# Transformer decoder layer with self-attention, cross-attention, feed-forward and gating

A Trainium2 kernel in raw Bass, and a series of changes to it. Each change is traced through the code, then its result is given.

The kernel handles 8 batches of 100 tokens of width 512, held as feature tiles in two halves of four batches. Most large operands are split into a high part, which Activation copies into a float32r tile, and a low part, which is the raw value minus the high part; each product of a weight chunk and an operand chunk is then three matmuls accumulated in one PSUM bank. Units run in the sequence `ORDER`, and counts on `gemm_done`, `act_evac`, `dve_evac`, `w_high` and `w_low` order the Tensor, Activation and Vector queues. SP loads weights and context batches into the single raw buffers `WR`, `ctR` and `cnR`, and reuses each one when a low-part semaphore shows that the previous contents were consumed. Cross-attention is a loop over batches pipelined across the queues, with two buffers for `ctH` and `ctL` and one for `cnH` and `cnL`.

## The inputs

The reference program's inputs, by name, type and shape:

~~~text
x: float32 [8, 100, 512]
ctx_1024: float32 [8, 722, 512]
L0_xattn_in_proj_w: float32 [1536, 512]
L0_xattn_in_proj_b: float32 [1536]
L0_xattn_out_proj_w: float32 [512, 512]
L0_xattn_out_proj_b: float32 [512]
L0_xattn_wq: float32 [512, 512]
L0_xattn_bq: float32 [512]
L0_xattn_wk: float32 [512, 512]
L0_xattn_bk: float32 [512]
L0_xattn_wv: float32 [512, 512]
L0_xattn_bv: float32 [512]
L0_xattn_w1: float32 [2048, 512]
L0_xattn_b1: float32 [2048]
L0_xattn_w2: float32 [512, 2048]
L0_xattn_b2: float32 [512]
L0_xattn_g1: float32 [512]
L0_xattn_be1: float32 [512]
L0_xattn_g2: float32 [512]
L0_xattn_be2: float32 [512]
L0_xattn_g3: float32 [512]
L0_xattn_be3: float32 [512]
L0_ffn_Wg: float32 [512, 8]
L0_ffn_w1: float32 [512, 2048]
L0_ffn_w2: float32 [2048, 512]
~~~

## The kernel

This version passes the check below. Parts that the changes do not touch are left out, as marked.

~~~python
from contextlib import ExitStack
import concourse.bass as bass
from concourse import mybir
F32 = mybir.dt.float32
F32R = mybir.dt.float32r
ALU = mybir.AluOpType
ACT = mybir.ActivationFunctionType
AX = mybir.AxisListType
P = 128
B, T, D = 8, 100, 512
M = 722
FF = 2048
NE = 8
N = B * T
HALF = N // 2
HB = B // 2
KC = D // P
MC = (M + P - 1) // P
MH = M // 2
MW = MH + 1
ML = M - (MC - 1) * P
NF = FF // D
EPS = 1e-5
F32_EPS = 1.1920928955078125e-07
SCALE = 1.0 / float(D) ** 0.5
U_Q, U_K, U_V, U_O, U_CQ, U_CK, U_CV = range(7)
U_F = 7
U_M = U_F + 2 * NF
NU = U_M + 2 * NF
KINDS = (["fp32", "fp32", "split", "residual", "split", "split_nobias", "residual"]
         + ["relu_bias", "down_residual"] + ["relu_bias", "down_add"] * (NF - 1)
         + ["relu", "down_first"] + ["relu", "down_add"] * (NF - 1))
ORDER = ([(U_Q, 0), (U_K, 0), (U_Q, 1), (U_K, 1), (U_V, 0), (U_O, 0), (U_V, 1), (U_O, 1)]
# ... lines 34 to 43 left out
                  (_down[1], 0), (_down[1], 1)]
        for _j in range(2, NF):
            ORDER += [(_up[_j], 0), (_up[_j], 1), (_down[_j], 0), (_down[_j], 1)]
POS = {nh: i for i, nh in enumerate(ORDER)}
LAST = {n: max(POS[n, 0], POS[n, 1]) for n in range(NU)}
SLOT = [n % 2 if n < U_F + 2 else [2, 1, 0][(n - U_F - 2) % 3] for n in range(NU)]
BEFORE = {n: max((m for m in range(n) if SLOT[m] == SLOT[n]), default=None) for n in range(NU)}
SPLIT_AT = {LAST[BEFORE[n]] + 1 + (n == U_F): n for n in range(2, NU) if BEFORE[n] is not None}
SPLIT_AT.update({0: 1, POS[U_F + 1, 0]: U_F + 2})
assert len(SPLIT_AT) == NU - 1
assert all(POS[n, 0] > at for at, n in SPLIT_AT.items())
C_BQ, C_BK, C_BV, C_BO, C_CBQ, C_CBK, C_CBV, C_B1 = 0, 4, 8, 12, 16, 20, 24, 28
C_B2, C_G1, C_E1, C_G2, C_E2, C_WG = 44, 48, 52, 56, 60, 64
C_ALL = C_WG + KC * NE
def act_writes(n):
    return KINDS[n] in ("fp32", "split", "split_nobias", "relu_bias", "relu")
def dve_writes(n):
    return KINDS[n] != "fp32"
def gemm_count(n, h, e):
    return KC * POS[n, h] + e + 1
def act_count(n, h, e):
    return KC * sum(act_writes(m) for m, _ in ORDER[:POS[n, h]]) + e + 1
def dve_count(n, h, e):
    return KC * sum(dve_writes(m) for m, _ in ORDER[:POS[n, h]]) + e + 1
def frees_on_act(n):
    return KINDS[n] in ("fp32", "relu_bias")
def build(nc, x, ctxt, ctxn, wts, consts, g3, be3, out):
    with ExitStack() as ctx:
        def sem(name):
            return ctx.enter_context(nc.semaphore(name))
# ... lines 74 to 82 left out
        HS = KC * HALF * 4
        def halves(name, region, dt=F32R, start=0, step=2 * HS):
            return [sb(name + str(h), region, start + step * h, [P, KC, HALF], dt) for h in range(2)]
        XH = halves("XH", "X")
        XL = halves("XL", "X", start=HS)
        XS = halves("XS", "X", F32)
        XT = halves("XT", "X", F32, HS)
# ... lines 90 to 92 left out
        AH = halves("AH", "R1")
        AL = halves("AL", "R1", start=HS)
        AT = halves("AT", "R1", F32, HS)
        QH = halves("QH", "R2")
        QL = halves("QL", "R2", start=HS)
        acc = halves("acc", "R2", F32, step=HS)
        tok = sb("tok", "R3", 0, [T, B, D])
        CTS = KC * 724 * 4
# ... lines 101 to 119 left out
        WH = [sb("WH%d" % i, r, o, [P, KC, D], F32R) for i, (r, o) in enumerate(wat)]
        WL = [sb("WL%d" % i, r, o + 8192, [P, KC, D], F32R) for i, (r, o) in enumerate(wat)]
        WR = sb("WR", "W", 32768, [P, KC, D])
# ... lines 123 to 152 left out
        ps = ctx.enter_context(nc.psum_tensor("ps", [P, 8, 512], F32))
# ... lines 154 to 160 left out
        gb_loaded = sem("gb_loaded")
        stored = sem("stored")
        pool_init = sem("pool_init")
        pads_set = sem("pads_set")
        pool_step = sem("pool_step")
        rstd_ready = sem("rstd_ready")
        xres_ready = sem("xres_ready")
        w_high = sem("w_high")
        w_low = sem("w_low")
        ct_high, ct_low = sem("ct_high"), sem("ct_low")
        cn_high, cn_low = sem("cn_high"), sem("cn_low")
        small_high, small_low = sem("small_high"), sem("small_low")
        gemm_done = sem("gemm_done")
        act_evac, dve_evac = sem("act_evac"), sem("dve_evac")
        dve_step = sem("dve_step")
        stats_ready = sem("stats_ready")
        nmr_ready = sem("nmr_ready")
        tok_ready = sem("tok_ready")
        to_tok = sem("to_tok")
        to_feat = sem("to_feat")
        x_high, x_ready = sem("x_high"), sem("x_ready")
# ... lines 182 to 188 left out
        c_att_sb = sem("c_att_sb")
        c_attT, c_attT_high, c_attT_low = sem("c_attT"), sem("c_attT_high"), sem("c_attT_low")
        g_rows, g_rows_sb, g_cols, g_shift = sem("g_rows"), sem("g_rows_sb"), sem("g_cols"), sem("g_shift")
        g_exp, g_weight = sem("g_exp"), sem("g_weight")
        out_ready = sem("out_ready")
        def half(t, h, k):
            return t[h][:, k, :]
        def tokens(t, b):
            return t[b // HB][:, :, b % HB * T:(b % HB + 1) * T]
        def bank(n, h, e):
            return e % 2 if (n, h) == (U_CV, 0) else e
        def raw(ap):
            return ap.bitcast(F32)
        operand = {}
        for n in range(NU):
            operand[n] = (XH, XL)
        operand[U_V] = operand[U_CK] = (QH, QL)
        operand[U_O] = operand[U_CV] = (AH, AL)
        for j in range(NF):
            operand[U_F + 2 * j + 1] = operand[U_M + 2 * j + 1] = (AH, AL)
        def wait_operand(eng, n, h, k):
            if n in (U_Q, U_K):
                eng.wait_ge(x_ready, KC * h + k + 1)
            elif n == U_V:
                eng.wait_ge(s_att_low, KC * h + k + 1)
            elif n in (U_O, U_CK):
                eng.wait_ge(dve_evac, dve_count(n - 1, h, k))
            elif n == U_CQ:
                eng.wait_ge(x_ready, 8 + KC * h + k + 1)
            elif n == U_CV:
                eng.wait_ge(c_attT_low, HB * (h + 1))
            elif n >= U_F and (n - U_F) % 2:
                eng.wait_ge(dve_evac, dve_count(n - 1, h, k))
            elif n < U_M:
                eng.wait_ge(x_ready, 16 + KC * h + k + 1)
            else:
                eng.wait_ge(x_ready, 24 + KC * h + k + 1)
        block = ctx.enter_context(nc.Block())
        @block.sync
        def _(sp):
# ... lines 229 to 232 left out
            load_x(1)
            sp.dma_start(cst[:, :], consts).then_inc(consts_loaded, 16)
            sp.dma_start(WR[:, 0:2, :], wts[0, :, 0:2, :]).then_inc(w0_loaded, 16)
            sp.dma_start(WR[:, 2:KC, :], wts[0, :, 2:KC, :]).then_inc(weights_loaded, 16)
            load_x(2)
            load_x(3)
            def load_weights(n):
                sp.wait_ge(w_low, KC * n)
                sp.dma_start(WR[:, :, :], wts[n]).then_inc(weights_loaded, 16)
            def load_ct(b):
                for i in range(2):
                    if b >= 1:
                        sp.wait_ge(ct_low, 2 * (b - 1) + i + 1)
                    sp.dma_start(ctR[:, 2 * i:2 * i + 2, :],
                                 ctxt[b, 2 * P * i:2 * P * (i + 1), :].rearrange("(k p) m -> p k m", p=P)
                                 ).then_inc(ct_loaded[i], 16)
            def load_cn(b):
                for i in range(3):
                    if b >= 1:
                        sp.wait_ge(cn_low, 3 * (b - 1) + i + 1)
                    if b == 0 and i == 2:
                        sp.wait_ge(pads_set, 1)
                    full = 2 if i < 2 else 1
                    sp.dma_start(cnR[:, 2 * i:2 * i + full, :],
                                 ctxn[b, 2 * P * i:2 * P * i + full * P, :].rearrange("(c p) d -> p c d", p=P)
                                 ).then_inc(cn_loaded[i], 16)
                    if i == 2:
                        sp.dma_start(cnR[0:ML, MC - 1, :], ctxn[b, (MC - 1) * P:M, :]).then_inc(cn_loaded[i], 16)
            load_ct(0)
            load_weights(1)
# ... lines 263 to 273 left out
            for b in range(B):
                if b + 2 < B:
                    load_cn(b + 2)
                if b + 4 < B:
                    load_ct(b + 4)
            sp.wait_ge(c_attT, B)
            sp.dma_start(tok[:, :, :], x.rearrange("b t d -> t b d")).then_inc(xres_loaded, 16)
            sp.dma_start(g3b[:, :], g3.partition_broadcast(P)).then_inc(gb_loaded, 16)
            sp.dma_start(be3b[:, :], be3.partition_broadcast(P)).then_inc(gb_loaded, 16)
            for n in range(U_F + 1, NU):
                load_weights(n)
            for b in range(B):
                sp.wait_ge(out_ready, b + 1)
                sp.dma_start(out[b], outb[:, b, :]).then_inc(stored, 16)
            sp.wait_ge(stored, 16 * B)
        @block.gpsimd
        def _(pool):
            pool.memset(ident[:, :], 0.0).then_inc(pool_step, 1)
            pool.wait_ge(pool_step, 1)
            pool.affine_select(out=ident[:, :], in_=ident[:, :], compare_op=ALU.not_equal, fill=1.0, base=0,
                               pattern=[[-1, P]], channel_multiplier=1).then_inc(pool_step, 1)
            pool.memset(nhalf[:, :], -0.5)
            pool.memset(ones2[:, :], 1.0)
            pool.wait_ge(pool_step, 2)
            pool.tensor_tensor(fold[:, :], ident[0:2 * NE, 0:NE], ident[0:2 * NE, NE:2 * NE],
                               ALU.add).then_inc(pool_init, 1)
            pool.memset(cnR[:, MC - 1, :], 0.0).then_inc(pads_set, 1)
            for t in (ctH[0], ctL[0]):
                pool.memset(t[:, :, M:724].bitcast(F32), 0.0).then_inc(pads_set, 1)
            def inverse_deviation(i, h):
                pool.wait_ge(stats_ready, i + 1)
                if i >= 1:
                    pool.wait_ge(rstd_ready, i)
                pool.tensor_scalar(veps[:, :], mv[:, HB * h:HB * (h + 1), 1], EPS, None,
                                   ALU.add).then_inc(pool_step, 1)
                pool.wait_ge(pool_step, i + 3)
                pool.tensor_tensor(rstd[:, HB * h:HB * (h + 1)], veps[:, :], nhalf[:, :],
                                   ALU.pow).then_inc(rstd_ready, 1)
            for i in range(4):
                inverse_deviation(i, i % 2)
            pool.wait_ge(gemm_done, gemm_count(U_CK, 0, KC - 1))
            pool.wait_ge(c_row, 1)
            for t in (ctH[1], ctL[1]):
                pool.memset(t[:, :, M:724].bitcast(F32), 0.0).then_inc(pads_set, 1)
            pool.memset(prob[0][:, M:MC * P], 0.0).then_inc(pads_set, 1)
            pool.wait_ge(gemm_done, gemm_count(U_CK, 1, KC - 1))
            pool.memset(prob[1][:, M:MC * P], 0.0).then_inc(pads_set, 1)
            for i in range(4, 6):
                inverse_deviation(i, i % 2)
            pool.wait_ge(xres_loaded, 16)
            pool.wait_ge(gb_loaded, 32)
            for b in range(B):
                pool.tensor_tensor(tok[:, b, :], tok[:, b, :], be3b[0:T, :], ALU.add).then_inc(xres_ready, 1)
            for i in range(6, 10):
                inverse_deviation(i, (i - 6) // 2)
        @block.tensor
        def _(pe):
            def unit(n, h, groups=range(KC)):
                at = POS[n, h]
                mh, ml = operand[n]
                for e in groups:
                    pn, ph = ORDER[at - 1]
                    if n == U_V and h == 0:
                        pe.wait_ge(s_att_low, e + 1)
                    elif n == U_O and h == 0:
                        pe.wait_ge(s_att_low, KC + e + 1)
                    elif (n, h) == (U_CV, 0) and e >= 2:
                        pe.wait_ge(dve_evac, dve_count(n, h, e - 2))
                    elif (n, h) == (U_CV, 1):
                        if e < 2:
                            pe.wait_ge(dve_evac, dve_count(U_CV, 0, e + 2))
                        elif e == 2:
                            pe.wait_ge(c_att_sb, B)
                        else:
                            pe.wait_ge(c_attT_low, B)
                    elif at >= 1:
                        if frees_on_act(pn):
                            pe.wait_ge(act_evac, act_count(pn, ph, e))
                        else:
                            pe.wait_ge(dve_evac, dve_count(pn, ph, e))
                    dst = ps[:, bank(n, h, e), 0:HALF]
                    for k in range(KC):
                        if e == 0:
                            wait_operand(pe, n, h, k)
                        if e == 0 and h == 0:
                            pe.wait_ge(w_low, KC * n + k + 1)
                        wh = WH[SLOT[n]][:, k, e * P:(e + 1) * P]
                        wl = WL[SLOT[n]][:, k, e * P:(e + 1) * P]
                        pe.matmul(dst, wh, half(mh, h, k), start=(k == 0), stop=False)
                        pe.matmul(dst, wh, half(ml, h, k), start=False, stop=False)
                        mm = pe.matmul(dst, wl, half(mh, h, k), start=False, stop=(k == KC - 1))
                    mm.then_inc(gemm_done, 1)
            def to_features(i, h, tiles):
                pe.wait_ge(tok_ready, 8 * i + HB * (h + 1))
                if i == 0 and h == 1:
                    pe.wait_ge(x_ready, KC)
                for k in range(KC):
                    for j in range(HB):
                        mm = pe.transpose(ps[:, 4 + k, j * T:(j + 1) * T], tiles[:, j, k * P:(k + 1) * P],
                                          ident[0:T, 0:T])
                    mm.then_inc(to_feat, 1)
            def to_tokens(i, h, n, src):
                pe.wait_ge(dve_evac, dve_count(n, h, KC - 1))
                for j in range(HB):
                    if i == 2 and h == 0:
                        pe.wait_ge(*((c_exp, B) if j < 2 else (c_probT_low, B)))
                    elif i == 4 and h == 1:
                        pe.wait_ge(out_ready, j + 1)
                    elif h == 1:
                        pe.wait_ge(x_ready, 8 * i + j + 1)
                    else:
                        pe.wait_ge(x_ready, 8 * min(i, 4))
                    for k in range(KC):
                        mm = pe.transpose(ps[0:T, 4 + j, k * P:(k + 1) * P], src[h][:, k, j * T:(j + 1) * T],
                                          ident[:, :])
                    mm.then_inc(to_tok, 1)
            def self_scores(h):
                pe.wait_ge(act_evac, act_count(U_K, h, KC - 1))
                pe.wait_ge(x_ready, 2 * KC)
                for j in range(HB):
                    cols = slice(j * T, (j + 1) * T)
                    for k in range(KC):
                        mm = pe.matmul(ps[0:T, 4 + h, cols], qT[h][:, k, cols], kT[h][:, k, cols],
                                       start=(k == 0), stop=(k == KC - 1))
                mm.then_inc(s_scores, 1)
            def self_prob_transpose(h):
                pe.wait_ge(s_norm, h + 1)
                for j in range(HB):
                    mm = pe.transpose(ps[0:T, 6 + h, j * T:(j + 1) * T], sprob[h][:, j, :], ident[0:T, 0:T])
                mm.then_inc(s_probT, 1)
            def self_attend(h):
                pe.wait_ge(s_probT_sb, h + 1)
                for k in range(KC):
                    if h == 0:
                        pe.wait_ge(act_evac, act_count(U_K, 1, k))
                    else:
                        pe.wait_ge(dve_evac, dve_count(U_V, 0, k))
                    for j in range(HB):
                        mm = pe.matmul(ps[:, k, j * T:(j + 1) * T], tok[:, HB * h + j, k * P:(k + 1) * P],
                                       sprobT[h][:, j, :], start=True, stop=True)
                    mm.then_inc(s_att, 1)
            def key_bias_rows(h):
                pe.wait_ge(dve_evac, dve_count(U_CQ, h, KC - 1))
                pe.wait_ge(small_low, 1)
                pe.wait_ge(x_ready, 16)
                for k in range(KC):
                    pe.matmul(ps[0:2, 6 + h, 0:HALF], bkS[:, k, :], half(QH, h, k), start=(k == 0), stop=False)
                    mm = pe.matmul(ps[0:2, 6 + h, 0:HALF], bkS[:, k, :], half(QL, h, k), start=False,
                                   stop=(k == KC - 1))
                mm.then_inc(c_row, 1)
            def key_bias_columns():
                pe.wait_ge(c_row_sb, 2)
                for b in range(B):
                    mm = pe.matmul(ps[0:T, 6, b:b + 1], crow[:, b * T:(b + 1) * T], ones2[:, :],
                                   start=True, stop=True)
                mm.then_inc(c_col, 1)
            def cross_scores(b):
                if b % HB == 0:
                    pe.wait_ge(dve_evac, dve_count(U_CK, b // HB, KC - 1))
                if b == 0:
                    pe.wait_ge(x_ready, 16)
                if b >= 1:
                    pe.wait_ge(c_exp, b)
                pe.wait_ge(pads_set, 3 if b == 0 else 5)
                qh, ql = tokens(AH, b), tokens(AL, b)
                for k in range(KC):
                    pe.wait_ge(ct_low, 2 * b + k // 2 + 1)
                    for i in range(2):
# ... lines 442 to 446 left out
                        mm = pe.matmul(dst, ql[:, k, :], ch, start=False, stop=(k == KC - 1))
                mm.then_inc(c_scores, 1)
            def cross_prob_transpose(b):
                pe.wait_ge(c_exp, b + 1)
                pe.wait_ge(pads_set, 6 if b == 0 else 7)
                if b == 0:
                    pe.wait_ge(c_col_sb, 1)
                if b >= 1:
                    pe.wait_ge(c_probT_low, b)
                for c in range(MC):
                    mm = pe.transpose(ps[:, 6 + c // 3, (c % 3) * T:(c % 3 + 1) * T],
                                      prob[b % 2][:, c * P:(c + 1) * P], ident[0:T, 0:T])
                mm.then_inc(c_probT, 1)
            def cross_attend(b):
                pe.wait_ge(c_probT_low, b + 1)
                if b == 0:
                    pe.wait_ge(dve_evac, dve_count(U_CK, 1, 2))
                else:
                    pe.wait_ge(c_att_sb, b)
                for c in range(MC):
                    pe.wait_ge(cn_low, 3 * b + c // 2 + 1)
                    ph, pl = ptH[b % 2][:, c * T:(c + 1) * T], ptL[b % 2][:, c * T:(c + 1) * T]
                    pe.matmul(ps[0:T, 2, :], ph, cnH[:, c, :], start=(c == 0), stop=False)
                    pe.matmul(ps[0:T, 2, :], ph, cnL[:, c, :], start=False, stop=False)
                    pe.matmul(ps[0:T, 2, :], pl, cnH[:, c, :], start=False,
                              stop=(c == MC - 1)).then_inc(c_chunk, 1)
            def cross_attend_transpose(b):
                pe.wait_ge(c_att_sb, b + 1)
                if b == 0:
                    pe.wait_ge(dve_evac, dve_count(U_CK, 1, 3))
                else:
                    pe.wait_ge(c_attT_low, b)
                for k in range(KC):
                    mm = pe.transpose(ps[:, 3, k * T:(k + 1) * T], utok[:, b % 2, k * P:(k + 1) * P],
                                      ident[0:T, 0:T])
                mm.then_inc(c_attT, 1)
            def gate_rows(h):
                pe.wait_ge(x_ready, 32)
                for k in range(KC):
                    pe.matmul(ps[0:2 * NE, 4 + h, 0:HALF], wgS[:, k, :], half(XH, h, k), start=(k == 0), stop=False)
                    mm = pe.matmul(ps[0:2 * NE, 4 + h, 0:HALF], wgS[:, k, :], half(XL, h, k), start=False,
                                   stop=(k == KC - 1))
                mm.then_inc(g_rows, 1)
            def gate_columns():
                pe.wait_ge(g_rows_sb, 2)
                for b in range(B):
                    mm = pe.matmul(ps[0:T, 6, b * NE:(b + 1) * NE], glog[:, b * T:(b + 1) * T], fold[:, :],
                                   start=True, stop=True)
                mm.then_inc(g_cols, 1)
            tiles = [tok[:, 0:HB, :], tok[:, HB:B, :]]
            tiles2 = [tok2[:, 0:HB, :], tok2[:, HB:B, :]]
# ... lines 498 to 504 left out
            unit(U_K, 1)
            self_prob_transpose(0)
            self_scores(1)
            self_attend(0)
            unit(U_V, 0, [0, 1, 2])
            self_prob_transpose(1)
            unit(U_V, 0, [3])
            self_attend(1)
            unit(U_O, 0)
            unit(U_V, 1)
            to_tokens(1, 0, U_O, XS)
            unit(U_O, 1, [0, 1, 2])
            to_features(1, 0, tiles[0])
            unit(U_O, 1, [3])
            unit(U_CQ, 0, [0])
            to_tokens(1, 1, U_O, XS)
            unit(U_CQ, 0, [1, 2, 3])
            to_features(1, 1, tiles[1])
            unit(U_CK, 0)
            unit(U_CQ, 1)
            key_bias_rows(0)
            unit(U_CK, 1, [0])
            key_bias_rows(1)
# ... lines 528 to 534 left out
                cross_attend(b)
                if b + 1 < B:
                    cross_prob_transpose(b + 1)
                if b + 2 < B:
                    cross_scores(b + 2)
                else:
                    unit(U_CV, 0, [[0, 1], [2, 3]][b + 2 - B])
                cross_attend_transpose(b)
            to_tokens(2, 0, U_CV, XS)
            unit(U_CV, 1)
            to_features(2, 0, xn[0])
            unit(U_F, 0, [0])
            to_tokens(2, 1, U_CV, XS)
            unit(U_F, 0, [1, 2, 3])
            unit(U_F + 1, 0, [0, 1, 2])
            to_features(2, 1, xn[1])
            unit(U_F + 1, 0, [3])
            for n, h in ORDER[POS[U_F, 1]:POS[U_M - 3, 1]]:
                unit(n, h)
            unit(U_M - 3, 1, [0])
            to_tokens(3, 0, U_M - 1, acc)
# ... lines 556 to 580 left out
        def _(act):
            def split_weights(n, k):
                if n == 0 and k == 0:
                    act.wait_ge(w0_loaded, 16)
                elif k == 0 or (n == 0 and k == 2):
                    act.wait_ge(weights_loaded, 16 * (n + 1))
                if k == 0 and BEFORE[n] is not None:
                    m, h = ORDER[LAST[BEFORE[n]]]
                    act.wait_ge(gemm_done, gemm_count(m, h, KC - 1))
                elif k == 0 and SLOT[n] == 2:
                    act.wait_ge(ct_low, 2 * B)
                    act.wait_ge(cn_low, 3 * B)
                act.activation(WH[SLOT[n]][:, k, :], WR[:, k, :], ACT.Copy).then_inc(w_high, 1)
            def split_ct(b, i):
                act.wait_ge(ct_loaded[i], 16 * (b + 1))
                if b == 1:
                    act.wait_ge(gemm_done, gemm_count(U_CK, 0, KC - 1))
                    act.wait_ge(c_row, 1)
                if b >= 2:
                    act.wait_ge(c_scores, b - 1)
                act.activation(ctH[b % 2][:, 2 * i:2 * i + 2, 0:M], ctR[:, 2 * i:2 * i + 2, :],
                               ACT.Copy).then_inc(ct_high, 1)
            def split_cn(b, i):
                act.wait_ge(cn_loaded[i], (16 if i < 2 else 32) * (b + 1))
                if b >= 1:
                    act.wait_ge(c_chunk, MC * (b - 1) + 2 * i + 2)
                act.activation(cnH[:, 2 * i:2 * i + 2, :], cnR[:, 2 * i:2 * i + 2, :],
                               ACT.Copy).then_inc(cn_high, 1)
            def unit(n, h, groups=range(KC)):
                for e in groups:
                    src = ps[:, bank(n, h, e), 0:HALF]
                    kind = KINDS[n]
                    if act_writes(n):
                        act.wait_ge(gemm_done, gemm_count(n, h, e))
                    if kind == "fp32":
                        dst, col = (qT, C_BQ) if n == U_Q else (kT, C_BK)
                        act.activation(half(dst, h, e), src, ACT.Identity,
                                       bias=cst[:, col + e:col + e + 1]).then_inc(act_evac, 1)
                    elif kind == "split":
                        dst, col = (AH, C_BV) if n == U_V else (QH, C_CBQ)
                        act.activation(half(dst, h, e), src, ACT.Identity,
                                       bias=cst[:, col + e:col + e + 1]).then_inc(act_evac, 1)
                    elif kind == "split_nobias":
                        act.activation(half(AH, h, e), src, ACT.Copy).then_inc(act_evac, 1)
                    elif kind == "relu_bias":
                        col = C_B1 + KC * ((n - U_F) // 2) + e
                        act.activation(half(AT, h, e), src, ACT.Relu, bias=cst[:, col:col + 1])
                        act.activation(half(AH, h, e), src, ACT.Relu,
                                       bias=cst[:, col:col + 1]).then_inc(act_evac, 1)
                    elif kind == "relu":
                        act.activation(half(AH, h, e), src, ACT.Relu).then_inc(act_evac, 1)
                    if POS[n, h] in SPLIT_AT:
                        for k in [[0, 1], [2], [3], []][e]:
                            split_weights(SPLIT_AT[POS[n, h]], k)
            def normalise(i, h, dst):
                act.wait_ge(nmr_ready, 2 * (i - 1) + h + 1)
                for j in range(HB // 2, HB):
                    b = HB * h + j
                    src = tok[:, b, :] if i == 3 else ps[0:T, 4 + j, :]
                    act.activation(dst[:, j, :], src, ACT.Identity, bias=nmr[:, b:b + 1],
                                   scale=rstd[:, b:b + 1]).then_inc(tok_ready, 1)
            def norm_features(i, h):
                for k in range(KC):
                    act.wait_ge(to_feat, 8 * i + KC * h + (KC if i == 2 else k + 1))
                    src = ps[:, 4 + k, 0:HALF]
                    if i in (0, 3):
                        act.activation(half(XH, h, k), src, ACT.Copy).then_inc(x_high, 1)
                        continue
                    gc, bc = (C_G1, C_E1) if i == 1 else (C_G2, C_E2)
                    gain, shift = cst[:, gc + k:gc + k + 1], cst[:, bc + k:bc + k + 1]
                    act.activation(half(XT, h, k), src, ACT.Identity, bias=shift, scale=gain)
                    act.activation(half(XH, h, k), src, ACT.Identity, bias=shift,
                                   scale=gain).then_inc(x_high, 1)
# ... lines 654 to 668 left out
            def key_bias_rows(h):
                act.wait_ge(c_row, h + 1)
                act.activation(crow[:, h * HALF:(h + 1) * HALF], ps[0:2, 6 + h, 0:HALF],
                               ACT.Copy).then_inc(c_row_sb, 1)
            def cross_exp(b):
                act.wait_ge(c_max, b + 1)
                if b == 1:
                    act.wait_ge(gemm_done, gemm_count(U_CK, 1, KC - 1))
                if b >= 2:
                    act.wait_ge(c_probT, b - 1)
                act.activation(prob[b % 2][:, 0:M].rearrange("p (i m) -> p i m", i=2), ps[0:T, 4:6, 0:MH],
                               ACT.Exp, bias=snb[:, b:b + 1], scale=SCALE,
                               accum_out=ssum[:, b:b + 1]).then_inc(c_exp, 1)
            def cross_probT(b):
                act.wait_ge(c_probT, b + 1)
                if b >= 2:
                    act.wait_ge(c_chunk, MC * (b - 1))
                act.activation(ptH[b % 2][:, :].rearrange("p (i m) -> p i m", i=2), ps[:, 6:8, 0:3 * T],
                               ACT.Copy).then_inc(c_probT_high, 1)
            def cross_attended(b):
                act.wait_ge(c_chunk, MC * (b + 1))
                act.wait_ge(c_rec, b + 1)
                if b >= 2:
                    act.wait_ge(c_attT, b - 1)
                act.activation(utok[:, b % 2, :], ps[0:T, 2, :], ACT.Copy,
                               scale=srec[:, b:b + 1]).then_inc(c_att_sb, 1)
            def cross_attendedT(b):
                act.wait_ge(c_attT, b + 1)
                act.activation(tokens(AH, b), ps[:, 3, 0:KC * T].rearrange("p (k t) -> p k t", k=KC),
                               ACT.Copy).then_inc(c_attT_high, 1)
# ... lines 699 to 731 left out
            normalise(1, 0, tiles[0])
            unit(U_O, 1, [2])
            norm_features(1, 0)
            unit(U_O, 1, [3])
            unit(U_CQ, 0, [0, 1, 2])
            normalise(1, 1, tiles[1])
            unit(U_CQ, 0, [3])
            norm_features(1, 1)
            unit(U_CK, 0)
            unit(U_CQ, 1)
            unit(U_CK, 1, [0])
            key_bias_rows(0)
            key_bias_rows(1)
            split_ct(1, 0)
            unit(U_CK, 1, [1])
            split_ct(1, 1)
            cross_exp(0)
            unit(U_CK, 1, [2, 3])
            cross_probT(0)
            split_ct(2, 0)
            cross_exp(1)
            split_ct(2, 1)
            for b in range(B):
                if b + 1 < B:
                    split_cn(b + 1, 0)
                cross_attended(b)
                if b + 1 < B:
                    cross_probT(b + 1)
                    split_cn(b + 1, 1)
                    split_cn(b + 1, 2)
                if b + 3 < B:
                    split_ct(b + 3, 0)
                if b + 2 >= B:
                    unit(U_CV, 0, [[0, 1], [2, 3]][b + 2 - B])
                if b + 2 < B:
                    cross_exp(b + 2)
                cross_attendedT(b)
                if b + 3 < B:
                    split_ct(b + 3, 1)
            unit(U_CV, 1, [0, 1])
            normalise(2, 0, xn[0])
            unit(U_CV, 1, [2, 3])
            norm_features(2, 0)
            unit(U_F, 0, [0, 1, 2])
            normalise(2, 1, xn[1])
            unit(U_F, 0, [3])
            unit(U_F + 1, 0, [0, 1, 2])
            norm_features(2, 1)
            unit(U_F + 1, 0, [3])
            for n, h in ORDER[POS[U_F, 1]:POS[U_M - 1, 1]]:
                unit(n, h)
            normalise(3, 0, tiles2[0])
            unit(U_M - 1, 1, [0, 1])
            norm_features(3, 0)
            unit(U_M - 1, 1, [2, 3])
            unit(U_M, 0)
            unit(U_M + 1, 0)
            normalise(3, 1, tiles2[1])
            unit(U_M + 2, 0, [0, 1, 2])
            norm_features(3, 1)
            unit(U_M + 2, 0, [3])
            unit(U_M, 1)
            for h in range(2):
                act.wait_ge(g_rows, h + 1)
                act.activation(glog[:, h * HALF:(h + 1) * HALF], ps[0:2 * NE, 4 + h, 0:HALF],
                               ACT.Copy).then_inc(g_rows_sb, 1)
            unit(U_M + 1, 1)
            unit(U_M + 2, 1)
            act.wait_ge(g_shift, 2)
            act.activation(gexp[:, :, :], gexp[:, :, :], ACT.Exp)
# ... lines 802 to 805 left out
        def _(dve):
            steps = [0]
            def settle(ins):
                steps[0] += 1
                ins.then_inc(dve_step, 1)
                dve.wait_ge(dve_step, steps[0])
            def split_weights(n, k):
                dve.wait_ge(w_high, KC * n + k + 1)
                dve.tensor_tensor(WL[SLOT[n]][:, k, :], WR[:, k, :], raw(WH[SLOT[n]][:, k, :]),
                                  ALU.subtract).then_inc(w_low, 1)
            def split_ct(b, i):
                dve.wait_ge(ct_high, 2 * b + i + 1)
                dve.tensor_tensor(ctL[b % 2][:, 2 * i:2 * i + 2, 0:M], ctR[:, 2 * i:2 * i + 2, :],
                                  raw(ctH[b % 2][:, 2 * i:2 * i + 2, 0:M]), ALU.subtract).then_inc(ct_low, 1)
            def split_cn(b, i):
                dve.wait_ge(cn_high, 3 * b + i + 1)
                dve.tensor_tensor(cnL[:, 2 * i:2 * i + 2, :], cnR[:, 2 * i:2 * i + 2, :],
                                  raw(cnH[:, 2 * i:2 * i + 2, :]), ALU.subtract).then_inc(cn_low, 1)
            def unit(n, h, groups=range(KC)):
                for e in groups:
                    src = ps[:, bank(n, h, e), 0:HALF]
                    kind = KINDS[n]
                    if act_writes(n) and dve_writes(n):
                        dve.wait_ge(act_evac, act_count(n, h, e))
                    elif dve_writes(n):
                        dve.wait_ge(gemm_done, gemm_count(n, h, e))
                    if kind == "split":
                        dh, dl, col = (AH, AL, C_BV) if n == U_V else (QH, QL, C_CBQ)
                        dve.scalar_tensor_tensor(out=half(dl, h, e), in0=src, scalar=cst[:, col + e:col + e + 1],
                                                 in1=raw(half(dh, h, e)), op0=ALU.add,
                                                 op1=ALU.subtract).then_inc(dve_evac, 1)
                    elif kind == "split_nobias":
                        dve.tensor_tensor(half(AL, h, e), src, raw(half(AH, h, e)),
                                          ALU.subtract).then_inc(dve_evac, 1)
                    elif kind == "relu_bias":
                        dve.tensor_tensor(half(AL, h, e), half(AT, h, e), raw(half(AH, h, e)),
                                          ALU.subtract).then_inc(dve_evac, 1)
                    elif kind == "relu":
                        dve.scalar_tensor_tensor(out=half(AL, h, e), in0=src, scalar=0.0, in1=raw(half(AH, h, e)),
                                                 op0=ALU.max, op1=ALU.subtract).then_inc(dve_evac, 1)
                    elif kind in ("residual", "down_residual"):
                        col = {U_O: C_BO, U_CV: C_CBV}.get(n, C_B2)
                        dst = XS if kind == "residual" else acc
                        settle(dve.scalar_tensor_tensor(out=half(dst, h, e), in0=src,
                                                        scalar=cst[:, col + e:col + e + 1],
                                                        in1=raw(half(XH, h, e)), op0=ALU.add, op1=ALU.add))
                        dve.tensor_tensor(half(dst, h, e), half(dst, h, e), raw(half(XL, h, e)),
                                          ALU.add).then_inc(dve_evac, 1)
                    elif kind == "down_first":
                        dve.tensor_copy(half(acc, h, e), src).then_inc(dve_evac, 1)
                    elif kind == "down_add":
                        dve.wait_ge(dve_evac, dve_count(n - 2, h, e))
                        dve.tensor_tensor(half(acc, h, e), src, half(acc, h, e), ALU.add).then_inc(dve_evac, 1)
                    if POS[n, h] in SPLIT_AT:
                        for k in [[0, 1], [2], [3], []][e]:
                            split_weights(SPLIT_AT[POS[n, h]], k)
# ... lines 862 to 875 left out
            def normalise(i, h, dst):
                dve.wait_ge(rstd_ready, {0: h, 1: 2 + h, 2: 4 + h, 3: 7 + 2 * h}[i] + 1)
                if i:
                    cols = slice(HB * h, HB * (h + 1))
                    dve.scalar_tensor_tensor(out=nmr[:, cols], in0=mv[:, cols, 0], scalar=-1.0, in1=rstd[:, cols],
                                             op0=ALU.mult, op1=ALU.mult).then_inc(nmr_ready, 1)
                for j in range(HB // 2 if i else HB):
                    b = HB * h + j
                    src = tok[:, b, :] if i in (0, 3) else ps[0:T, 4 + j, :]
                    dve.tensor_scalar(dst[:, j, :], src, mv[:, b, 0:1], rstd[:, b:b + 1], ALU.subtract,
                                      ALU.mult).then_inc(tok_ready, 1)
            def norm_features(i, h, chunks=range(KC)):
                for k in chunks:
                    dve.wait_ge(x_high, 8 * i + KC * h + k + 1)
                    src = ps[:, 4 + k, 0:HALF] if i in (0, 3) else half(XT, h, k)
                    dve.tensor_tensor(half(XL, h, k), src, raw(half(XH, h, k)), ALU.subtract).then_inc(x_ready, 1)
# ... lines 892 to 909 left out
            def cross_max(b):
                dve.wait_ge(c_scores, b + 1)
                settle(dve.tensor_reduce(smx[:, b:b + 1], ps[0:T, 4:6, 0:MH], AX.XY, ALU.max))
                settle(dve.tensor_scalar(smx[:, b:b + 1], smx[:, b:b + 1], cshift[:, b:b + 1], -SCALE, ALU.add,
                                         ALU.mult))
                dve.scalar_tensor_tensor(out=snb[:, b:b + 1], in0=cshift[:, b:b + 1], scalar=SCALE,
                                         in1=smx[:, b:b + 1], op0=ALU.mult, op1=ALU.add).then_inc(c_max, 1)
            def cross_probT(b):
                dve.wait_ge(c_probT_high, b + 1)
                dve.tensor_tensor(ptL[b % 2][:, :].rearrange("p (i m) -> p i m", i=2), ps[:, 6:8, 0:3 * T],
                                  raw(ptH[b % 2][:, :].rearrange("p (i m) -> p i m", i=2)),
                                  ALU.subtract).then_inc(c_probT_low, 1)
            def cross_recip(b):
                dve.wait_ge(c_exp, b + 1)
                dve.reciprocal(srec[:, b:b + 1], ssum[:, b:b + 1]).then_inc(c_rec, 1)
            def cross_attendedT(b):
                dve.wait_ge(c_attT_high, b + 1)
                dve.tensor_tensor(tokens(AL, b), ps[:, 3, 0:KC * T].rearrange("p (k t) -> p k t", k=KC),
                                  raw(tokens(AH, b)), ALU.subtract).then_inc(c_attT_low, 1)
# ... lines 929 to 986 left out
            dve.tensor_tensor(wgS[:, :, NE:2 * NE], cst[:, C_WG:C_ALL].rearrange("p (k e) -> p k e", k=KC),
                              raw(wgS[:, :, 0:NE]), ALU.subtract).then_inc(small_low, 1)
            unit(U_K, 0)
            split_ct(0, 0)
# ... lines 991 to 1030 left out
            unit(U_CK, 1, [2, 3])
            cross_recip(0)
            cross_probT(0)
            split_ct(2, 0)
            cross_max(1)
            split_ct(2, 1)
            for b in range(B):
                if b + 1 < B:
                    split_cn(b + 1, 0)
                    cross_recip(b + 1)
                    cross_probT(b + 1)
                    split_cn(b + 1, 1)
                    split_cn(b + 1, 2)
                if b + 3 < B:
                    split_ct(b + 3, 0)
                if b + 2 < B:
                    cross_max(b + 2)
                else:
                    unit(U_CV, 0, [[0, 1], [2, 3]][b + 2 - B])
                cross_attendedT(b)
                if b + 3 < B:
                    split_ct(b + 3, 1)
            statistics(0, 8)
            unit(U_CV, 1, [0])
            normalise(2, 0, xn[0])
            unit(U_CV, 1, [1, 2, 3])
            norm_features(2, 0)
            unit(U_F, 0, [0])
            statistics(1, 8 + HB)
            unit(U_F, 0, [1])
            normalise(2, 1, xn[1])
            unit(U_F, 0, [2, 3])
# ... lines 1063 to 1110 left out
def kernel(**inputs):
# ... lines 1112 to 1141 left out
    args = [nc.dram_tensor(n, v.shape, mb.dt.from_np(v.dtype), kind="ExternalInput").ap() for n, v in arrays.items()]
    args.append(nc.dram_tensor("out", (B, T, D), F32, kind="ExternalOutput").ap())
# ... lines 1144 to 1147 left out
~~~

## The check

Each version is built for the chip and then run in the instruction-level simulator with its race detector on. The run must end, and the outputs must be finite and agree with the reference within bounds. A version can fail by a data race (a PSUM bank conflict among them), a semaphore race, a deadlock, NaN or inf, wrong values, a read of memory that it has not written, or a refusal by the build. The simulator fills memory that was never written with NaN and refuses most reads of bytes that still belong to an earlier tile.

## Change 1, to the kernel above

~~~diff
--- before.py
+++ after.py
@@ -169,6 +169,7 @@
         w_low = sem("w_low")
         ct_high, ct_low = sem("ct_high"), sem("ct_low")
         cn_high, cn_low = sem("cn_high"), sem("cn_low")
+        cn_low_pool = sem("cn_low_pool")
         small_high, small_low = sem("small_high"), sem("small_low")
         gemm_done = sem("gemm_done")
         act_evac, dve_evac = sem("act_evac"), sem("dve_evac")
@@ -195,6 +196,11 @@
             return t[h][:, k, :]
         def tokens(t, b):
             return t[b // HB][:, :, b % HB * T:(b % HB + 1) * T]
+        def wait_cn_low(eng, b, i):
+            if b >= 1 and i == 2:
+                eng.wait_ge(cn_low_pool, b)
+            else:
+                eng.wait_ge(cn_low, i + 1 if b == 0 else 3 + 2 * (b - 1) + i + 1)
         def bank(n, h, e):
             return e % 2 if (n, h) == (U_CV, 0) else e
         def raw(ap):
@@ -249,7 +255,7 @@
             def load_cn(b):
                 for i in range(3):
                     if b >= 1:
-                        sp.wait_ge(cn_low, 3 * (b - 1) + i + 1)
+                        wait_cn_low(sp, b - 1, i)
                     if b == 0 and i == 2:
                         sp.wait_ge(pads_set, 1)
                     full = 2 if i < 2 else 1
@@ -309,6 +315,10 @@
                 pool.wait_ge(pool_step, i + 3)
                 pool.tensor_tensor(rstd[:, HB * h:HB * (h + 1)], veps[:, :], nhalf[:, :],
                                    ALU.pow).then_inc(rstd_ready, 1)
+            def split_cn(b, i):
+                pool.wait_ge(cn_high, 3 * b + i + 1)
+                pool.tensor_tensor(cnL[:, 2 * i:2 * i + 2, :], cnR[:, 2 * i:2 * i + 2, :],
+                                   raw(cnH[:, 2 * i:2 * i + 2, :]), ALU.subtract).then_inc(cn_low_pool, 1)
             for i in range(4):
                 inverse_deviation(i, i % 2)
             pool.wait_ge(gemm_done, gemm_count(U_CK, 0, KC - 1))
@@ -318,6 +328,8 @@
             pool.memset(prob[0][:, M:MC * P], 0.0).then_inc(pads_set, 1)
             pool.wait_ge(gemm_done, gemm_count(U_CK, 1, KC - 1))
             pool.memset(prob[1][:, M:MC * P], 0.0).then_inc(pads_set, 1)
+            for b in range(1, B):
+                split_cn(b, 2)
             for i in range(4, 6):
                 inverse_deviation(i, i % 2)
             pool.wait_ge(xres_loaded, 16)
@@ -464,7 +476,7 @@
                 else:
                     pe.wait_ge(c_att_sb, b)
                 for c in range(MC):
-                    pe.wait_ge(cn_low, 3 * b + c // 2 + 1)
+                    wait_cn_low(pe, b, c // 2)
                     ph, pl = ptH[b % 2][:, c * T:(c + 1) * T], ptL[b % 2][:, c * T:(c + 1) * T]
                     pe.matmul(ps[0:T, 2, :], ph, cnH[:, c, :], start=(c == 0), stop=False)
                     pe.matmul(ps[0:T, 2, :], ph, cnL[:, c, :], start=False, stop=False)
@@ -589,7 +601,8 @@
                     act.wait_ge(gemm_done, gemm_count(m, h, KC - 1))
                 elif k == 0 and SLOT[n] == 2:
                     act.wait_ge(ct_low, 2 * B)
-                    act.wait_ge(cn_low, 3 * B)
+                    for i in (1, 2):
+                        wait_cn_low(act, B - 1, i)
                 act.activation(WH[SLOT[n]][:, k, :], WR[:, k, :], ACT.Copy).then_inc(w_high, 1)
             def split_ct(b, i):
                 act.wait_ge(ct_loaded[i], 16 * (b + 1))
@@ -754,20 +767,19 @@
             for b in range(B):
                 if b + 1 < B:
                     split_cn(b + 1, 0)
+                    split_cn(b + 1, 1)
                 cross_attended(b)
                 if b + 1 < B:
                     cross_probT(b + 1)
-                    split_cn(b + 1, 1)
                     split_cn(b + 1, 2)
                 if b + 3 < B:
                     split_ct(b + 3, 0)
+                    split_ct(b + 3, 1)
                 if b + 2 >= B:
                     unit(U_CV, 0, [[0, 1], [2, 3]][b + 2 - B])
                 if b + 2 < B:
                     cross_exp(b + 2)
                 cross_attendedT(b)
-                if b + 3 < B:
-                    split_ct(b + 3, 1)
             unit(U_CV, 1, [0, 1])
             normalise(2, 0, xn[0])
             unit(U_CV, 1, [2, 3])
@@ -1037,19 +1049,18 @@
             for b in range(B):
                 if b + 1 < B:
                     split_cn(b + 1, 0)
+                    split_cn(b + 1, 1)
                     cross_recip(b + 1)
                     cross_probT(b + 1)
-                    split_cn(b + 1, 1)
-                    split_cn(b + 1, 2)
+                if b + 2 < B:
+                    cross_max(b + 2)
                 if b + 3 < B:
                     split_ct(b + 3, 0)
-                if b + 2 < B:
-                    cross_max(b + 2)
-                else:
+                if b + 2 >= B:
                     unit(U_CV, 0, [[0, 1], [2, 3]][b + 2 - B])
-                cross_attendedT(b)
                 if b + 3 < B:
                     split_ct(b + 3, 1)
+                cross_attendedT(b)
             statistics(0, 8)
             unit(U_CV, 1, [0])
             normalise(2, 0, xn[0])
~~~

The subtraction that fills the third `cnL` chunk for batches from 1 on moves to the Pool queue under `cn_low_pool`, and the Activation and Vector loops reorder `split_cn`, `split_ct` and `cross_max`. Two things are to be checked: whether every count in `wait_cn_low` stands for the chunk its waiter uses, and whether the reordered queues can always advance without waiting on each other in a circle.

Vector posts `cn_low` three times for batch 0 and, for batches 1 to 7, only for chunks 0 and 1, so chunk i of batch b ends at 3 + 2(b - 1) + i + 1, the formula in `wait_cn_low`. Pool posts `cn_low_pool` once per batch from batch 1 on, after `cn_high` 3b + 3, so count b is batch b. Activation's last pair, 17 and 7, equals the totals. Each Activation copy from batch 1 on waits for `c_chunk` 6(b - 1) + 2i + 2; matmuls complete in program order (the Trainium skill, "TensorE: Matmul & The Clock Gate"), so the old `cnH` and `cnL` chunk is no longer read. The counts hold.

In pass b, Activation's early copies need `c_chunk` 6b + 2 and 6b + 4 from `cross_attend(b)`, whose chunks were split one pass before. Both `split_ct(b + 3, i)` need `c_scores` b + 2, also older. Vector's `cross_max(b + 2)` needs `cross_scores(b + 2)`, which needs `c_exp` b + 2 and `ct_low` 2b + 6, both older. Pool's `pads_set` posts precede its splits. Each of these waits is met by an earlier pass or by an earlier step of the same pass, so no circle forms.

Verdict: it passes the check.

Result: the version passed the check.

## Change 2, on top of change 1

~~~diff
--- before.py
+++ after.py
@@ -771,6 +771,7 @@
                 cross_attended(b)
                 if b + 1 < B:
                     cross_probT(b + 1)
+                    split_cn(b + 1, 1)
                     split_cn(b + 1, 2)
                 if b + 3 < B:
                     split_ct(b + 3, 0)
~~~

The Activation queue's batch loop gains a `split_cn(b + 1, 1)` call after `cross_probT(b + 1)`, besides the one before `cross_attended(b)`. Two things are to be checked: whether the `cn_high` counts awaited by both low-part `split_cn` functions each stand for the named chunk, and whether `cnR` and `cnH` chunk 1 are free of other accesses whenever the Activation queue copies between them.

Waiters take chunk i of batch b at `cn_high` 3b + i + 1, so batch 1 owns counts 4, 5 and 6. In pass b = 0 Activation now posts 4 for chunk 0, 5 for chunk 1, 6 for chunk 1 again and 7 for chunk 2. Vector's two waits get their chunks, but Pool's `split_cn(1, 2)` wakes at 6, before chunk 2 is copied.

Both `split_cn(1, 1)` calls write `cnH[:, 2:4, :]`. Between them Activation waits for `c_chunk` 6, `c_rec` 1 and `c_probT` 2, and the second call waits for `cn_loaded[1]` 32 and `c_chunk` 4. None of these is posted by an instruction that waited for the first copy's `cn_high` 5, so the second write of `cnH` is unordered against the first, which is a data race.

A chip is exposed too: at count 5 Vector can post `cn_low` 5, which lets SP load batch 2 into `cnR` chunk 1 under the second copy. Pool's miscount is met afterwards, because the second copy itself posts count 6.

Verdict: it fails with a data race.

Result: the version failed with a data race.

~~~text
RaceCondition: Single-core race (core 0)
WRITE(cnH_80) without proper synchronization with prior op WRITE(cnH_80) which is Activation instruction #132, but this WRITE is only synchronized with Activation instructions through #129.
Prior Instruction I-4312 : ACT Activation wait:S[c_chunk]>=4 out=[dt.float32r@cnH_80_set+1024:[[3072, 128], [1, 1024]]] in=[dt.float32@cnR_100_set+1024:[[3072, 128], [1, 1024]], 0, 1, 0] func=ActivationFunctionType.Copy  update:S[cn_high]++1
Current Instruction I-4320 : ACT Activation wait:S[c_chunk]>=4 out=[dt.float32r@cnH_80_set+1024:[[3072, 128], [1, 1024]]] in=[dt.float32@cnR_100_set+1024:[[3072, 128], [1, 1024]], 0, 1, 0] func=ActivationFunctionType.Copy  update:S[cn_high]++1
~~~

## Change 3, on top of change 1

~~~diff
--- before.py
+++ after.py
@@ -751,7 +751,10 @@
             unit(U_CQ, 0, [3])
             norm_features(1, 1)
             unit(U_CK, 0)
-            unit(U_CQ, 1)
+            for e in range(KC):
+                unit(U_CQ, 1, [e])
+                if e < 3:
+                    split_cn(0, e)
             unit(U_CK, 1, [0])
             key_bias_rows(0)
             key_bias_rows(1)
@@ -780,16 +783,16 @@
                 if b + 2 < B:
                     cross_exp(b + 2)
                 cross_attendedT(b)
-            unit(U_CV, 1, [0, 1])
+                if b == B - 2:
+                    for k in range(KC):
+                        split_weights(U_F, k)
             normalise(2, 0, xn[0])
-            unit(U_CV, 1, [2, 3])
             norm_features(2, 0)
             unit(U_F, 0, [0, 1, 2])
             normalise(2, 1, xn[1])
             unit(U_F, 0, [3])
-            unit(U_F + 1, 0, [0, 1, 2])
             norm_features(2, 1)
-            unit(U_F + 1, 0, [3])
+            unit(U_F + 1, 0)
             for n, h in ORDER[POS[U_F, 1]:POS[U_M - 1, 1]]:
                 unit(n, h)
             normalise(3, 0, tiles2[0])
@@ -799,9 +802,9 @@
             unit(U_M, 0)
             unit(U_M + 1, 0)
             normalise(3, 1, tiles2[1])
-            unit(U_M + 2, 0, [0, 1, 2])
+            unit(U_M + 2, 0, [0, 1])
             norm_features(3, 1)
-            unit(U_M + 2, 0, [3])
+            unit(U_M + 2, 0, [2, 3])
             unit(U_M, 1)
             for h in range(2):
                 act.wait_ge(g_rows, h + 1)
~~~

On the Activation queue, `split_cn(0, e)` calls join the `U_CQ` groups, explicit `split_weights(U_F, k)` calls replace `unit(U_CV, 1)`, and the `U_F + 1` and `U_M + 2` groups shift around `norm_features`. Two things are to be checked: whether the `w_high` increments for `U_F` come once each and in unit order, and whether `cn_high` rises exactly once per chunk in the order its waiters count.

`U_CV` has kind `residual`, so on Activation `unit(U_CV, 1)` did nothing but `split_weights(U_F, k)` for k from 0 to 3. The block at `b == B - 2` makes the same four calls, after the split of `U_CV` at `unit(U_CK, 1)` and before `unit(U_F, 0)` splits `U_F + 1`. The `w_high` order holds.

The loop's first `split_cn(1, 0)` waits for `c_chunk` 2 from `cross_attend(0)`, which waits for `cn_low` 1, posted by Vector after `cn_high` 1. The version it starts from passes with no `split_cn` between `normalise(1, 0, tiles[0])` and the loop, so batch 0 is copied ahead of that stretch.

The added `split_cn(0, 0)` copies it again. Meanwhile `cn_low` 1 releases SP's `load_cn(1)` into `cnR[:, 0:2, :]`, which takes `cn_loaded[0]` to 32. The added call waits for 16 only, so it reads `cnR` while the DMA may be writing it: a data race. The added copies also hand batch 1's counts, 4 to 6, to batch 0; that is met later, since the racing copy posts count 4.

Verdict: it fails with a data race.

Result: the version failed with a data race.

~~~text
RaceCondition: Single-core race (core 0)
READ(cnR_100) without proper synchronization with prior op WRITE(cnR_100) that updates cn_loaded0 to 32, but this READ only waited on cn_loaded0 >= 16. The prior op is SDMA packets on HWDGE queue of SP (qSPDynamicHW) engines 0,1,2,3,4,5,6,7,8,9,10,11,12,13,14,15 (#21 on engine 0).
Prior Instruction I-163 :  SP DMACopy wait:S[cn_low]>=1 out=[dt.float32@cnR_100_set:[[3072, 128], [512, 2], [1, 512]]] in=[dt.float32@ctxn_in_set+369664:[[512, 128], [65536, 2], [1, 512]]] queue=qSPDynamicHW mode=Copy oob_is_err=True cce_op=AluOpType.bypass single_packet=False ant_dge_precooked=True  update:S[cn_loaded0]+=16
[cut]
~~~
